# A change to a kernel

A Trainium2 kernel in Tile for eight cores. Each change is traced through the code before it is run; then its result is given, and at the end why.

## The inputs

From the reference program:

~~~python
kernel_name = 'mk_adj_resnorm_d2_adj_r2_68d674'
_drawn_inputs = setup_float32
def setup_float32(seed: int=0):
    np.random.seed(seed)
    _w = jnp.asarray
    def _rec_inputs():
        import jax
        import jax.numpy as jnp
        _gk = jax.random.key(0)
        x = -0.000929 + 1 * jax.random.normal(jax.random.fold_in(_gk, 1), (8192, 64), jnp.float32)
        _a = jax.random.bernoulli(jax.random.fold_in(_gk, 2), 0.000488281, (8192, 8192))
        _a = jnp.logical_or(_a, jnp.swapaxes(_a, -1, -2))
        _a = jnp.logical_or(_a, jnp.eye(8192, dtype=bool))
        _af = _a.astype(jnp.float32)
        adj = _af
        return (x, adj)
    x, adj = _rec_inputs()
    def _L0_gnn_setup():
        import jax, jax.numpy as jnp
        import numpy as np
        N = 8192
        D_IN = 64
        D_OUT = 64
        EDGE_P = 0.002
        key = jax.random.key(0)
        kx, ka, kw = jax.random.split(key, 3)
        X = jax.random.normal(kx, (N, D_IN), dtype=jnp.float32)
        adj = (jax.random.uniform(ka, (N, N)) < EDGE_P).astype(jnp.float32)
        W = jax.random.normal(kw, (D_OUT, 2 * D_IN), dtype=jnp.float32) * (1.0 / np.sqrt(2 * D_IN))
        return {'X': X, 'adj': adj, 'W': W}
    _L0_gnn_all = _L0_gnn_setup()
    _L0_gnn_in = {k: v for k, v in _L0_gnn_all.items() if k in ('W',)}
    del _L0_gnn_all
    def _L1_gnn_setup():
        import jax, jax.numpy as jnp
        import numpy as np
        N = 8192
        IN_C = 64
        OUT_C = 64
        key = jax.random.key(0)
        k1, k2, k3 = jax.random.split(key, 3)
        x = jax.random.normal(k1, (N, IN_C), dtype=jnp.float32)
        adj = jax.random.uniform(k2, (N, N), dtype=jnp.float32)
        scale = jnp.sqrt(6.0 / (IN_C + OUT_C))
        weight = jax.random.uniform(k3, (IN_C, OUT_C), dtype=jnp.float32, minval=-scale, maxval=scale)
        return {'x': x, 'adj': adj, 'weight': weight}
    _L1_gnn_all = _L1_gnn_setup()
    _L1_gnn_in = {k: v for k, v in _L1_gnn_all.items() if k in ('weight',)}
    del _L1_gnn_all
    return {'x': x, 'adj': adj, 'L0_gnn_W': _L0_gnn_in['W'], 'L1_gnn_weight': _L1_gnn_in['weight']}
def setup_float32(seed=0):
    import zlib
    import numpy as np
    out = dict(_drawn_inputs(seed))
    spreads = {}
    factors = {}
    for name, (base, spread) in spreads.items():
        noise = np.random.default_rng([zlib.crc32(name.encode()), seed]).standard_normal(out[name].shape)
        drawn = base * np.exp(spread * noise) if base else spread * noise
        out[name] = jnp.asarray(drawn.astype(out[name].dtype))
    for name, factor in factors.items():
        out[name] = (out[name] * factor).astype(out[name].dtype)
    return out
def setup_inputs():
    return {k: jnp.asarray(v).astype(jnp.bfloat16) for k, v in setup_float32(0).items()}
~~~

## The kernel

This version passes the check below.

~~~python
from contextlib import ExitStack
from concourse import bass, mybir
from concourse.libnrt import PhysicalAddress
from concourse.masks import make_identity
from concourse.replica_groups import get_dma_mask_from_physical, logical_to_physical_core_id
BF = mybir.dt.bfloat16
F32 = mybir.dt.float32
ALU = mybir.AluOpType
ACTF = mybir.ActivationFunctionType
ET = mybir.EngineType
N, D, R = 8192, 64, 8
NT = 8
NCH = 64
EPS = 1e-5
GROUPS = [list(range(8))]
def input_shard_spec():
    return {}
def kernel(tc, ins, outs):
    nc = tc.nc
    x, adj, W, Wg = ins["x"], ins["adj"], ins["L0_gnn_W"], ins["L1_gnn_weight"]
    out = outs[0]
    pid = nc.gpsimd.partition_id()
    with ExitStack() as st:
        big = st.enter_context(tc.sbuf_pool(name="big", bufs=1))
        shr = st.enter_context(tc.sbuf_pool(name="shr", bufs=1))
        work = st.enter_context(tc.sbuf_pool(name="work", bufs=2))
        stage = st.enter_context(tc.sbuf_pool(name="stage", bufs=7))
        pT = st.enter_context(tc.psum_pool(name="pT", bufs=2))
        pL = st.enter_context(tc.psum_pool(name="pL", bufs=2))
        pM = st.enter_context(tc.psum_pool(name="pM", bufs=2))
        pA = st.enter_context(tc.psum_pool(name="pA", bufs=1))
        xs = shr.tile([128, R, NT * D], BF, name="xs", tag="s0")
        sT = shr.tile([128, R, 4, 128], BF, name="sT", tag="s1")
        wsb = big.tile([D, 2 * D], BF, name="wsb")
        wg = big.tile([D, D], BF, name="wg")
        at = [big.tile([128, 32, 128, 2], BF, name=f"at{t}") for t in range(NT)]
        ident = big.tile([128, 128], BF, name="ident")
        identf = big.tile([128, 128], F32, name="identf")
        ye = big.tile([128, NCH, 66], BF, name="ye")
        wt = big.tile([128, 2, 2 * D], BF, name="wt")
        wcc = big.tile([D, D], BF, name="wcc")
        xm = big.tile([128, NT, D], BF, name="xm")
        sx = big.tile([128, 4, 128], BF, name="sx")
        xw1 = big.tile([128, NT, D], F32, name="xw1")
        x1 = big.tile([128, NT, 2, D], BF, name="x1")
        zm = [big.tile([128, 1, D], BF, name=f"zm{t}") for t in range(NT)]
        epst = big.tile([128, 1], F32, name="epst")
        epsd = big.tile([128, 1], F32, name="epsd")
        with tc.manual_schedule(engines={ET.PE, ET.SP, ET.DVE, ET.Activation, ET.Pool}):
            xv = x[:, :].rearrange("(g r kp t) f -> g kp r (t f)", g=4, r=R, t=NT)
            for g in range(4):
                nc.sync.dma_start(out=xs[32 * g:32 * g + 32, :, :], in_=xv[g])
            pid_sp = nc.sync.partition_id()
            nc.vector.memset(epst[:], EPS)
            warm = work.tile([128, 1], F32, name="warm")
            nc.scalar.activation(warm[:], epst[:], ACTF.Sqrt)
            pieces = {}
            def rows_of(t, ib):
                rows = adj[bass.ds(pid_sp * 256 + 2048 * ib, 256), :]
                return rows.rearrange("(kp t) (g c) -> t g kp c", t=NT, g=4)[t]
            SPLIT = {t: ((0, 4), (4, 8)) for t in range(NT - 1)}
            SPLIT[NT - 1] = ((0, 4), (4, 6), (6, 8))
            def load(t):
                for h, (r0, r1) in enumerate(SPLIT[t]):
                    for ib in range(4):
                        w = (r1 - r0) * 256
                        s = stage.tile([128, w], BF, name=f"stg{w}", bufs=7 if w == 1024 else 8)
                        nc.sync.dma_start(out=s[:], in_=rows_of(t, ib)[:, :, r0 * 256:r1 * 256])
                        if (t, h, ib) == (0, 0, 1):
                            nc.sync.dma_start(out=wsb[:], in_=W[:, :])
                        if (t, h, ib) == (0, 1, 1):
                            nc.sync.dma_start(out=wg[:], in_=Wg[:, :])
                        pieces[t, h, ib] = s
            def flip(t, ib, h, part=None):
                s = pieces[t, h, ib]
                r0, r1 = SPLIT[t][h]
                sv = s[:]
                if part is not None:
                    sv = s[:, part[0] * 256:part[1] * 256]
                    r0, r1 = r0 + part[0], r0 + part[1]
                nr = r1 - r0
                iv = sv.bitcast(F32).rearrange("p (r k b) -> p r b k", r=nr, b=4)
                of = at[t][:, r0 * 4:r1 * 4, :, :].rearrange("p a i two -> p a (i two)").bitcast(F32)
                ov = of[:, :, ib * 32:(ib + 1) * 32].rearrange("p (r b) i -> p r b i", b=4)
                nc.vector.transpose(ov, iv)
            for t in range(NT):
                load(t)
            wz = work.tile([128, 128], BF, name="wz")
            nc.vector.memset(wz[:], 0.0)
            pwz = pL.tile([128, 256], F32, name="pa")
            def warm_up(n):
                for _ in range(n):
                    nc.tensor.matmul(pwz[:, 0:128], lhsT=wz[:], rhs=wz[:], start=True, stop=True)
            warm_up(50)
            make_identity(nc, ident[:])
            nc.gpsimd.tensor_copy(identf[:], ident[:])
            nc.gpsimd.memset(ye[:, :, 64:66], 1.0)
            cen = work.tile([D, D], F32, name="cen")
            nc.vector.tensor_scalar(cen[:], ident[0:D, 0:D], 1.0 / D, None, op0=ALU.subtract)
            def xtr(r2):
                pt = pT.tile([128, 8, 128], BF, name="pt")
                for k in range(8):
                    nc.tensor.transpose(pt[:, k, :], xs[:, r2 * 2 + k // 4, (k % 4) * 128:(k % 4 + 1) * 128], ident[:])
                eng = nc.vector.tensor_copy if r2 in (1, 2) else nc.scalar.copy
                eng(sT[:, r2 * 2:r2 * 2 + 2, :, :].rearrange("p r q k -> p (r q) k"), pt[:])
            def ymm(r2):
                for r in range(2 * r2, 2 * r2 + 2):
                    py = pM.tile([128, 8, D], F32, name="pm")
                    for k in range(4):
                        nc.tensor.matmul(py[:, 2 * k:2 * k + 2, :], lhsT=sT[:, r, k, :], rhs=wt[:, 1, :], start=True, stop=True)
                    nc.scalar.copy(ye[:, r * 8:r * 8 + 8, 0:D], py[:])
            xtr(0)
            flip(0, 0, 0)
            nc.vector.memset(wt[:], 0.0)
            xtr(1)
            flip(0, 1, 0)
            pw3 = pM.tile([128, 2 * D], BF, name="pm")
            for h in range(2):
                for w in range(2):
                    nc.tensor.transpose(pw3[h * D:(h + 1) * D, w * D:(w + 1) * D], wsb[:, w * D:(w + 1) * D], ident[0:D, 0:D])
            for w in (1, 0):
                for h in range(2):
                    nc.scalar.copy(wt[h * D:(h + 1) * D, w, h * D:(h + 1) * D], pw3[h * D:(h + 1) * D, w * D:(w + 1) * D])
            wf = work.tile([D, D], F32, name="wf")
            wtc = work.tile([D, D], F32, name="wtc")
            ymm(0)
            xtr(2)
            xtr(3)
            ymm(1)
            ymm(2)
            def own_rows():
                nc.gpsimd.tensor_copy(sx[:].rearrange("p q k -> p (q k)"),
                                      sT[:].rearrange("p r q k -> p r (q k)")[:, bass.ds(pid, 1), :].rearrange("p a k -> p (a k)"))
                nc.gpsimd.tensor_copy(xm[:].rearrange("p t f -> p (t f)"),
                                      xs[:, bass.ds(pid, 1), :].rearrange("p a k -> p (a k)"))
            def xw1_mm():
                py = pM.tile([128, 8, D], F32, name="pm")
                for k in range(4):
                    nc.tensor.matmul(py[:, 2 * k:2 * k + 2, :], lhsT=sx[:, k, :], rhs=wt[:, 0, :], start=True, stop=True)
                nc.scalar.copy(xw1[:], py[:])
            def wcc_a():
                pw = pM.tile([128, 128], F32, name="pm")
                nc.tensor.matmul(pw[0:D, 0:D], lhsT=wf[:], rhs=cen[:], start=True, stop=True)
                nc.scalar.copy(wtc[:], pw[0:D, 0:D])
            def wcc_b():
                pw2 = pM.tile([128, 128], F32, name="pm")
                nc.tensor.matmul(pw2[0:D, 0:D], lhsT=wtc[:], rhs=cen[:], start=True, stop=True)
                nc.scalar.copy(wcc[:], pw2[0:D, 0:D])
            def lhs(t, r, tau):
                return at[t][:, r * 4 + tau // 2, :, tau % 2]
            pas, us = {}, {}
            def l1(t, rs):
                if t not in pas:
                    pas[t] = pL.tile([128, 256], F32, name="pa")
                for r in rs:
                    for tau in range(NT):
                        nc.tensor.matmul(pas[t][:, 0:65], lhsT=lhs(t, r, tau), rhs=ye[:, r * 8 + tau, 0:65],
                                         start=(r == 0 and tau == 0), stop=(r == R - 1 and tau == NT - 1))
            flip(0, 2, 0)
            flip(0, 3, 0)
            l1(0, range(2))
            ymm(3)
            l1(0, range(2, 4))
            own_rows()
            nc.scalar.copy(wf[:], wg[:])
            wcc_a()
            for ib in range(4):
                flip(0, ib, 1)
            l1(0, range(4, 8))
            wcc_b()
            zall = shr.tile([128, R, NT, D], BF, name="zall", tag="s0")
            yall = shr.tile([128, 2, R, 4 * D], BF, name="yall", tag="s1")
            nc.gpsimd.memset(yall[:], 0.0)
            def keep_warm(t, n):
                for _ in range(n):
                    nc.tensor.matmul(pas[t][:, 128:192], lhsT=ident[:], rhs=ident[:, 0:D], start=False, stop=False,
                                     skip_group_check=True)
            def postA(t, fast=False):
                pa = pas[t]
                deg = work.tile([128, 1], F32, name="deg")
                nc.vector.tensor_scalar(deg[:], pa[:, 64:65], 1.0, None, op0=ALU.max)
                h = work.tile([128, D], F32, name="h")
                u = work.tile([128, D], F32, name="u")
                rstd = work.tile([128, 1], F32, name="rstd")
                mv = work.tile([128, 2], F32, name="mv")
                if fast:
                    xd = work.tile([128, D], F32, name="xd")
                    nc.scalar.activation(xd[:], xm[:, t, :], ACTF.Copy, scale=deg[:])
                    nc.scalar.activation(epsd[:], deg[:], ACTF.Square, scale=EPS ** 0.5)
                    nc.vector.scalar_tensor_tensor(h[:], xw1[:, t, :], deg[:], pa[:, 0:D], op0=ALU.mult, op1=ALU.add)
                    nc.vector.scalar_tensor_tensor(u[:], h[:], 0.0, xd[:], op0=ALU.max, op1=ALU.add)
                else:
                    nc.vector.reciprocal(deg[:], deg[:])
                    nc.vector.scalar_tensor_tensor(h[:], pa[:, 0:D], deg[:], xw1[:, t, :], op0=ALU.mult, op1=ALU.add)
                    nc.vector.scalar_tensor_tensor(u[:], h[:], 0.0, xm[:, t, :], op0=ALU.max, op1=ALU.add)
                if fast:
                    st6 = work.tile([128, 6], F32, name="st6")
                    nc.vector.bn_stats(st6[:], u[:])
                    nc.vector.bn_aggr(mv[:], st6[:])
                us[t] = (u, mv, rstd)
            def post_tr(t, fast=False):
                u, mv, rstd = us[t]
                pt = pM.tile([128, 128], F32, name="pm")
                nc.tensor.transpose(pt[0:D, :], u[:], identf[:])
                uT = work.tile([D, 128], BF, name="uT")
                if fast:
                    nc.scalar.copy(uT[:], pt[0:D, :])
                    nc.scalar.activation(rstd[:], mv[:, 1:2], ACTF.Sqrt, bias=epsd[:], scale=1.0)
                else:
                    junk = work.tile([128, D], F32, name="junk")
                    nc.scalar.activation(junk[:], u[:], ACTF.Identity, scale=-1.0 / D, accum_out=mv[:, 0:1])
                    junk = work.tile([128, D], F32, name="junk")
                    nc.scalar.activation(junk[:], u[:], ACTF.Square, bias=mv[:, 0:1], accum_out=mv[:, 1:2])
                    nc.scalar.activation(rstd[:], mv[:, 1:2], ACTF.Sqrt, bias=epst[:], scale=1.0 / D)
                    nc.scalar.copy(uT[:], pt[0:D, :])
                us[t] += (uT,)
            def post_mm(t):
                u, mv, rstd, uT = us[t]
                pz = pM.tile([128, D], F32, name="pm")
                nc.tensor.matmul(pz[:], lhsT=uT[:], rhs=wcc[:], start=True, stop=True)
                us[t] += (pz,)
            def postB(t, fast=False):
                u, mv, rstd, uT, pz = us[t]
                nc.vector.reciprocal(rstd[:], rstd[:])
                if fast:
                    nc.vector.tensor_scalar(zm[t][:, 0, :], pz[:], rstd[:], None, op0=ALU.mult)
                else:
                    nc.scalar.activation(zm[t][:, 0, :], pz[:], ACTF.Copy, scale=rstd[:])
            def post_x1(t, fast=False):
                u, mv, rstd, uT, pz = us[t]
                x1f = work.tile([128, D], F32, name="x1f")
                nc.gpsimd.tensor_scalar(x1f[:], u[:], mv[:, 0:1], rstd[:],
                                        op0=ALU.subtract if fast else ALU.add, op1=ALU.mult)
                nc.gpsimd.tensor_copy(x1[:, t, 0, :], x1f[:])
                nc.gpsimd.tensor_tensor(x1[:, t, 1, :], x1f[:], x1[:, t, 0, :], op=ALU.subtract)
            acc = [pA.tile([128, 2, D], F32, name=f"acc{g}") for g in range(2)]
            acc += [pT.tile([128, 2, D], F32, name="pt") for g in range(2)]
            started = [False] * 4
            left = {(t, tau, r) for t in range(NT) for tau in range(NT) for r in range(R)}
            def l2(units):
                for t, tau, r in units:
                    left.remove((t, tau, r))
                    g = t // 2
                    done = not any(q[0] // 2 == g for q in left)
                    nc.tensor.matmul(acc[g][:, t % 2, :], lhsT=lhs(t, r, tau), rhs=zall[:, r, tau, :],
                                     start=not started[g], stop=done, skip_group_check=True)
                    started[g] = True
            def l2_x1(t):
                g = t // 2
                for k in range(2):
                    nc.tensor.matmul(acc[g][:, t % 2, :], lhsT=ident[:], rhs=x1[:, t, k, :], start=not started[g], stop=False,
                                     skip_group_check=True)
                    started[g] = True
            def avail(tmax, taumax):
                return sorted((q for q in left if q[0] <= tmax and q[1] <= taumax), key=lambda q: (q[1], q[0], q[2]))
            with tc.collective(replica_groups=GROUPS, shared_outs=[zall[:], yall[:]], sems=NT + 2) as cc:
                def send(dst, src, k):
                    inc = cc.remote_dma_broadcast_einops(dst, src, remote_sem=cc.sems[k], repeat="R p t f -> S p R t f")
                    cc.wait_inc(cc.sems[k], inc, acquire=[dst])
                def send_z(t):
                    send(zall[:, :, t:t + 1, :], zm[t][:], t)
                L = NT - 1
                xw1_mm()
                for t in range(1, NT):
                    p = t - 1
                    l2(avail(p, p - 1)[:48 if t > 4 else 32])
                    flip(t, 0, 0)
                    flip(t, 1, 0)
                    if t < 4:
                        flip(t, 2, 0)
                        flip(t, 3, 0)
                        l1(t, range(*SPLIT[t][0]))
                    if t == 1:
                        flip(t, 0, 1)
                        flip(t, 1, 1)
                    postA(p)
                    post_tr(p)
                    l2(avail(p, p - 1)[:16 if t < 5 else 30])
                    post_mm(p)
                    if t < 4:
                        if t > 1:
                            flip(t, 0, 1)
                            flip(t, 1, 1)
                        else:
                            flip(t, 2, 1)
                            flip(t, 3, 1)
                    else:
                        flip(t, 2, 0)
                        flip(t, 3, 0)
                    postB(p)
                    send_z(p)
                    post_x1(p)
                    rest = avail(p, p - 1)
                    l2(rest[:len(rest) - 6] if t == L else rest)
                    if t >= 4:
                        l1(t, range(*SPLIT[t][0]))
                    if t < 4:
                        keep_warm(t, 20)
                    if t >= 4:
                        flip(t, 0, 1)
                        flip(t, 1, 1)
                    if t > 1:
                        flip(t, 2, 1)
                        flip(t, 3, 1, (0, 2) if 4 <= t < L else None)
                    if t < L:
                        l2_x1(p)
                    if t == L:
                        own = sorted(q for q in left if q[0] == L and q[1] < p and q[2] < 4)
                        l1(t, range(*SPLIT[t][1]))
                        for ib in range(3):
                            flip(t, ib, 2)
                        flip(t, 3, 2, (0, 1))
                        l2(avail(p, p - 1) + own[:8])
                        l1(t, range(R - 2, R - 1))
                        flip(t, 3, 2, (1, 2))
                        l1(t, range(R - 1, R))
                    elif t >= 4:
                        l1(t, range(4, 6))
                        flip(t, 3, 1, (2, 4))
                        l1(t, range(6, 8))
                    else:
                        l1(t, range(4, 8))
                postA(L, True)
                l2_x1(L - 1)
                fill = sorted(avail(L, L - 1), key=lambda q: q[0] >= 4)
                l2(fill[:29])
                post_tr(L, True)
                l2(fill[29:43])
                post_mm(L)
                postB(L, True)
                send_z(L)
                post_x1(L, True)
                l2(fill[43:97])
                sq = work.tile([128, NT, D], F32, name="sq")
                var = [work.tile([128, 2], F32, name=f"var{k}") for k in range(4)]
                rs = [work.tile([128, 2], F32, name=f"rs{k}") for k in range(4)]
                def part(k, slot):
                    return yall[:, k // 2, slot, (k % 2) * 2 * D:(k % 2 + 1) * 2 * D]
                def squares(k):
                    for q in range(2):
                        nc.scalar.activation(sq[:, 2 * k + q, :], acc[k][:, q, :], ACTF.Square, scale=D ** -0.5,
                                             accum_out=var[k][:, q:q + 1])
                def root(k):
                    nc.scalar.activation(rs[k][:], var[k][:], ACTF.Sqrt, bias=epst[:], scale=1.0)
                def scale(k):
                    nc.vector.reciprocal(rs[k][:], rs[k][:])
                    nc.vector.tensor_tensor(part(k, 0).rearrange("p (q f) -> p q f", q=2), acc[k][:],
                                            rs[k][:].unsqueeze(2).to_broadcast([128, 2, D]), op=ALU.mult)
                l2(avail(1, L))
                squares(0)
                root(0)
                l2(avail(3, L))
                squares(1)
                root(1)
                l2_x1(L)
                scale(0)
                l2(avail(5, L))
                scale(1)
                squares(2)
                root(2)
                l2(avail(7, L))
                squares(3)
                root(3)
                scale(2)
                scale(3)
                for arm in tc.SwitchCoreId([ET.Pool], n=256):
                    rank = arm.logical % 8
                    root0 = logical_to_physical_core_id(arm.logical - rank, arm.node_id_4, trn_type="TRN2")
                    pa = PhysicalAddress.from_phys(root0)
                    mask = get_dma_mask_from_physical(int(arm) % 128, root0)
                    if rank:
                        for k in range(4):
                            cc.remote_dma(part(k, rank), part(k, 0), remote_sem=cc.sems[NT + k // 2],
                                          pid=pa.pnc, routing_id=pa.rid, dma_engine_mask=mask)
                    else:
                        inc = 0
                        for q in range(1, 8):
                            ps = logical_to_physical_core_id(arm.logical + q, arm.node_id_4, trn_type="TRN2")
                            inc += bin(get_dma_mask_from_physical(ps, root0)).count("1")
                        for g in range(2):
                            cc.wait_inc(cc.sems[NT + g], 2 * inc, acquire=[yall[:, g]])
            ov = out[:, :].rearrange("(g r kp t) f -> g kp r (t f)", g=4, r=R, t=NT)
            with tc.If(pid_sp == 0):
                for h in range(2):
                    for g in range(4):
                        nc.sync.dma_start(out=ov[g][:, :, h * 256:(h + 1) * 256], in_=yall[32 * g:32 * g + 32, h, :, :])
~~~

## The check

Each version is built for the chip and then run in the instruction-level simulator with its race detector on. The run must end, and the outputs must be finite and agree with the reference within bounds. A version can fail by a data race, a semaphore race, a deadlock, NaN or inf, wrong values, a read of memory that it has not written, or a refusal by the build. The simulator fills memory that was never written with NaN and refuses most reads of bytes that still belong to an earlier tile. Tile gives a tile its slot at its first write; tiles of one tag take their slots in the order in which the code first writes them, while other ready work may be reordered; a deadlock over slots is found when the kernel is built. The race detector takes semaphore waits and drains, with what follows from them, as order. Queue order serves between TensorE's matmuls and transposes, except in the row-tile case below; on another engine it does not order a compute instruction's write after an earlier compute instruction's read, whatever the distance. It also counts as data races, when nothing orders them, two engines on one PSUM bank and 32-partition quadrant, reads included; two matmuls from different row tiles of one tiling mode into one bank and quadrant; and two Pool instructions in which different Q7 cores both read or both write the same 16 partitions, the cores being counted from each operand's start partition. A wait on an engine's compute instruction covers its earlier compute instructions. Most reads of SBUF or PSUM bytes last written under another tensor's name are refused, padding included.

## Change 1, to the kernel above

~~~diff
--- before.py
+++ after.py
@@ -336,8 +336,11 @@
                 rs = [work.tile([128, 2], F32, name=f"rs{k}") for k in range(4)]
                 def part(k, slot):
                     return yall[:, k // 2, slot, (k % 2) * 2 * D:(k % 2 + 1) * 2 * D]
-                def squares(k):
-                    for q in range(2):
+                def squares(k, split=True):
+                    if split:
+                        nc.vector.scalar_tensor_tensor(sq[:, 2 * k + 1, :], acc[k][:, 1, :], 1.0 / D, acc[k][:, 1, :],
+                                                       op0=ALU.mult, op1=ALU.mult, accum_out=var[k][:, 1:2])
+                    for q in range(1 if split else 2):
                         nc.scalar.activation(sq[:, 2 * k + q, :], acc[k][:, q, :], ACTF.Square, scale=D ** -0.5,
                                              accum_out=var[k][:, q:q + 1])
                 def root(k):
@@ -356,7 +359,7 @@
                 scale(0)
                 l2(avail(5, L))
                 scale(1)
-                squares(2)
+                squares(2, False)
                 root(2)
                 l2(avail(7, L))
                 squares(3)
~~~

### Trace

1. The diff, hunk by hunk.
   - Hunk 1: `squares(k)` becomes `squares(k, split=True)`. With split, VectorE issues `scalar_tensor_tensor` with output `sq[:, 2k+1, :]`, inputs `acc[k][:, 1, :]` twice, immediate scalar `1.0 / D`, and `accum_out=var[k][:, 1:2]`. ScalarE's loop shrinks to q = 0. Tiles: `sq` (work, F32), `var0..3`, PSUM `acc[k]` (pA for k = 0, 1; pT for k = 2, 3).
   - Hunk 2: `squares(2)` becomes `squares(2, False)`, so k = 2 keeps both ScalarE activations. k = 0, 1, 3 are split.

2. Operand legality of the new VectorE instruction. The instruction is `scalar_tensor_tensor(sq[...], acc[k][:, 1, :], 1.0 / D, acc[k][:, 1, :], ...)`. in0 is `acc[k][:, 1, :]` and in1 is the same slice. Where do these live? `acc = [pA.tile([128, 2, D], F32, ...)]` and `pT.tile(...)`; both pools come from `tc.psum_pool`. Thus both tensor inputs are in PSUM. The Trainium skill, PSUM page, says that a VectorE instruction may take at most one tensor input from PSUM, and that given two, the chip reads the second as zeros and reports no error. Pointer scalars are excepted, but in1 is a [128, 64] tensor stream, and the scalar is an immediate. The listed exceptions are the MATCH_VALUE_LOAD pairs; this is neither.

3. Do other VectorE calls show the same shape? `scalar_tensor_tensor(h[:], pa[:, 0:D], deg[:], xw1[:, t, :], ...)` has one PSUM tensor, with `xw1` in SBUF. The fast form has `xw1` and `pa`: one PSUM. `scale` multiplies `acc[k][:]` by `rs[k]` broadcast from SBUF: one PSUM. So the new call is the only one with two PSUM streams; no printed line exercises that form.

4. What follows from it? Two readings: the builder or simulator refuses the two-PSUM operand, or in1 reads as zeros. With zeros, in0 · (1/D) · 0 = 0, so var[k][:,1] = 0; `root` gives sqrt(0 + 1e-5) ≈ 0.00316, the reciprocal is ≈ 316, and odd tiles t = 1, 3, 7 are scaled by 316 instead of 1/std. That would be finite and grossly wrong. A third reading, a simulator that reads both streams truly, gives sum(x²)/64, the same as ScalarE's Square with scale 64^-0.5. Which of these applies rests on how the build treats the rule; the rule is a static one on the operands' memory, visible at build time from the tensors' spaces.

5. Bank conflict question: ScalarE reads `acc[k][:, 0, :]` while VectorE reads `acc[k][:, 1, :]`. Each tile is 128·4 = 512 bytes, padded to one bank, so both engines read one bank and all four quadrants. The skill counts read against read as a collision. Is there order? Both come inside `tc.manual_schedule`, which still leaves Tile the semaphores; its bank-level dependency tracking serializes same-bank pairs of two engines within a tensor. VectorE comes first, ScalarE waits. That closes as ordered, though it removes the parallelism sought.

6. `sq` and `var[k]` writers: VectorE writes `sq[:, 2k+1]` and `var[k][:, 1:2]`; ScalarE writes index 2k and column 0. They are disjoint bytes, and both are read under the same names by `root(k)`, which reads `var[k][:]` after both. Tile follows the dependency on `var[k]` as on any tile. Does the accumulator start from something unwritten? The activation form uses the same `accum_out` style; whether the VectorE form adds op1's results is not printed, and the operand rule decides earlier.

7. Order on queues. VectorE around it: `squares(0)` in split form precedes `scale(0)`; `squares(1)` precedes `scale(0)` too; then `scale(1)`, and `squares(3)` precedes `scale(2)`. `scale(0)` waits for `root(0)`, which waits for ScalarE's q = 0, which waits on the earlier VectorE instruction. `scale(2)` waits on `root(2)`, ahead of `squares(3)` on ScalarE. No backward wait arises, so no cycle.

8. PE against the new reads: `squares(0)` comes after `l2(avail(1, L))`. Group 0 has finished, as `left` holds no t ≤ 1, and `l2_x1(L)` writes `acc[3]`, before `l2(avail(7, L))` and `squares(3)`. Groups occupy separate banks. No new race.

9. Hunk 2 restores the old two activations for k = 2; nothing is altered there.

10. Weighing. The sole fault is two PSUM tensor inputs on one VectorE instruction, met on every schedule. A refusal at build is met before any run; the zero-read path would give wrong values. Since the operands' memory spaces are known statically, refusal is the likelier first failure, with wrong values as the alternative.

Verdict before the run: the build refuses it (chance of passing: 9 in 100).

### Result

The version was refused by the build.

~~~text
AssertionError: scalar_tensor_tensor: in0 and in1 cannot both be in PSUM; an instruction reads at most one non-scalar input from PSUM (copy one to SBUF first)
~~~

## Trying a fix

Step 2 found this fault: `in0` and `in1` of the message's `scalar_tensor_tensor` are both `acc[k][:, 1, :]`, a PSUM slice. One must come from SBUF, so VectorE first copies the slice into `sq[:, 2 * k + 1, :]`, which the instruction overwrites anyway.

~~~diff
--- before.py
+++ after.py
@@ -339,5 +339,6 @@
                 def squares(k, split=True):
                     if split:
-                        nc.vector.scalar_tensor_tensor(sq[:, 2 * k + 1, :], acc[k][:, 1, :], 1.0 / D, acc[k][:, 1, :],
+                        nc.vector.tensor_copy(sq[:, 2 * k + 1, :], acc[k][:, 1, :])
+                        nc.vector.scalar_tensor_tensor(sq[:, 2 * k + 1, :], acc[k][:, 1, :], 1.0 / D, sq[:, 2 * k + 1, :],
                                                        op0=ALU.mult, op1=ALU.mult, accum_out=var[k][:, 1:2])
                     for q in range(1 if split else 2):
~~~

The instruction now has one PSUM input and one SBUF input, the form `postA` already uses. Output and `in1` are the same 64 elements, so each is read before it is overwritten. No tile is added, and Tile orders the copy, the product and ScalarE's read of the bank. The remaining risk, hidden by the refusal, is whether `accum_out` here sums the products of `op1`; otherwise `var[k][:, 1:2]` would be wrong. Chance of passing: 85 in 100.

The patched version passed the check.

The pass confirms that the build takes one PSUM and one SBUF input, and that `accum_out` gives a sum within the reference bounds; the patched version was not run on a chip. The patch removes the second PSUM input and keeps the split for k = 0, 1 and 3. Its cost is one more instruction per split call: VectorE makes the copy, and so reads `acc[k][:, 1, :]` in two instructions. No other printed place needs mending.

## Why change 1 failed

The rule that decides the case is the limit of one tensor input from PSUM per VectorE instruction; the assertion states it, and so does the Trainium skill's PSUM page, which exempts pointer scalars. Naming one slice twice still makes two inputs. Before the change these lines were safe because ScalarE's `Square` activation takes a single tensor, so no second PSUM input could arise.

On a chip. The build refuses this version, so no program exists and nothing reaches a chip.

The trace in hindsight. Step 2 decided it, by placing both inputs in PSUM through the pool lines and setting them against the limit. Step 3's search holds: no other printed call has two PSUM streams. Step 4's arithmetic holds on recount, for tiles 1, 3 and 7. It left the choice between refusal and zeros open; step 10 judged refusal likelier, and the result bears that out. Step 6 is wrong that `root(k)` reads both tiles: it reads only `var[k]`, and in the refused version nothing reads `sq`. That does not touch the verdict. Step 6 left open whether the VectorE `accum_out` sums the op1 results, and the patched version's pass supports that it does. The conclusions of steps 5, 7 and 8, on bank order, queues and PE writes, were not tested by the refused version; the patched version keeps that structure and passed with no race or deadlock.

To carry over. When work on a PSUM accumulator moves from a one-input ScalarE activation to a two-input VectorE instruction, trace both tensor operands to their pools: at most one may be in PSUM, even when both name the same slice.
